# A change to a kernel

A Trainium2 kernel in Tile for eight cores. Each change is traced through the code before it is run; then its result is given, and at the end why.

## The inputs

From the reference program:

~~~python
kernel_name = 'mk_cond_resid_d2_seqx_r2_10ffca'
_drawn_inputs = setup_float32
def setup_float32(seed: int=0):
    np.random.seed(seed)
    _w = jnp.asarray
    def _rec_inputs():
        import jax
        import jax.numpy as jnp
        _rk = jax.random.key(0)
        x = -7.109e-05 + 0.9999 * jax.random.normal(jax.random.fold_in(_rk, 1), (8, 1024, 512), jnp.float32)
        _lenS = 1024 - jax.random.randint(jax.random.fold_in(_rk, 7), (8,), 0, max(1, 1024 // 4) + 1, jnp.int32)
        _lenS2 = 1024 - jax.random.randint(jax.random.fold_in(_rk, 8), (8,), 0, max(1, 1024 // 4) + 1, jnp.int32)
        cond_1024 = -0.00356592 + 0.997978 * jax.random.normal(jax.random.fold_in(_rk, 11), (8, 512), jnp.float32)
        return (x, cond_1024)
    x, cond_1024 = _rec_inputs()
    def _L0_cond_setup():
        import jax, jax.numpy as jnp
        import numpy as np
        import math
        N, T, D, H = (128, 256, 512, 512)
        key = jax.random.key(0)
        k1, k2, k3, k4 = jax.random.split(key, 4)
        x = jax.random.normal(k1, (N, T, D), dtype=jnp.float32)
        h0 = jax.random.normal(k2, (N, H), dtype=jnp.float32)
        Wx = jax.random.normal(k3, (D, H), dtype=jnp.float32) / math.sqrt(D)
        Wh = jax.random.normal(k4, (H, H), dtype=jnp.float32) / math.sqrt(H)
        b = jnp.zeros((H,), dtype=jnp.float32)
        return {'x': x, 'h0': h0, 'Wx': Wx, 'Wh': Wh, 'b': b}
    _L0_cond_all = _L0_cond_setup()
    _L0_cond_in = {k: v for k, v in _L0_cond_all.items() if k in ('Wx', 'Wh', 'b')}
    del _L0_cond_all
    def _L1_cond_setup():
        import jax, jax.numpy as jnp
        import numpy as np
        N, T, D, H = (128, 256, 512, 512)
        key = jax.random.key(0)
        k1, k2, k3, k4 = jax.random.split(key, 4)
        x = jax.random.normal(k1, (N, T, D), dtype=jnp.float32)
        h0 = jax.random.normal(k2, (N, H), dtype=jnp.float32)
        Wx = jax.random.normal(k3, (D, H), dtype=jnp.float32) / np.sqrt(D)
        Wh = jax.random.normal(k4, (H, H), dtype=jnp.float32) / np.sqrt(H)
        b = jnp.zeros((H,), dtype=jnp.float32)
        return {'x': x, 'h0': h0, 'Wx': Wx, 'Wh': Wh, 'b': b}
    _L1_cond_all = _L1_cond_setup()
    _L1_cond_in = {k: v for k, v in _L1_cond_all.items() if k in ('Wx', 'Wh', 'b')}
    del _L1_cond_all
    return {'x': x, 'cond_1024': cond_1024, 'L0_cond_Wx': _L0_cond_in['Wx'], 'L0_cond_Wh': _L0_cond_in['Wh'], 'L0_cond_b': _L0_cond_in['b'], 'L1_cond_Wx': _L1_cond_in['Wx'], 'L1_cond_Wh': _L1_cond_in['Wh'], 'L1_cond_b': _L1_cond_in['b']}
def setup_float32(seed=0):
    import zlib
    import numpy as np
    out = dict(_drawn_inputs(seed))
    spreads = {'L0_cond_b': (0.0, 0.1), 'L1_cond_b': (0.0, 0.1)}
    factors = {}
    for name, (base, spread) in spreads.items():
        noise = np.random.default_rng([zlib.crc32(name.encode()), seed]).standard_normal(out[name].shape)
        drawn = base * np.exp(spread * noise) if base else spread * noise
        out[name] = jnp.asarray(drawn.astype(out[name].dtype))
    for name, factor in factors.items():
        out[name] = (out[name] * factor).astype(out[name].dtype)
    return out
def setup_inputs():
    return {k: jnp.asarray(v).astype(jnp.bfloat16) for k, v in setup_float32(0).items()}
~~~

## The kernel

This version passes the check below.

~~~python
import concourse.bass as bass
import concourse.tile as tile
from concourse import mybir
from concourse.libnrt import PhysicalAddress, get_dma_mask_from_physical, logical_to_physical_core_id
from concourse.masks import make_identity
BF = mybir.dt.bfloat16
F32 = mybir.dt.float32
AF = mybir.ActivationFunctionType
ALU = mybir.AluOpType
ET = mybir.EngineType
T = 1024
D = 512
K = 4
L = 22
C = (T + L - 1) // L
NP = L // 2
CL = T - (C - 1) * L
WARM = (14, 12)
WARMUPS = 6
TOL = D * 2.0 ** -16
W2 = WARM[1]
ORDER = list(range(W2, L)) + list(range(W2))
GROUPS = [(12, 13), (14, 15), (16, 17), (18,), (19,), (20, 21)] + [(j, j + 1) for j in range(0, W2, 2)]
ODD = [g[0] for g in GROUPS if len(g) == 1 and g[0] % 2]
MO = 66
def input_shard_spec():
    return {
        "x": (("core_a", "core_b", "hbm"), None, None),
        "cond_1024": (("core_a", "core_b", "hbm"), None),
    }
def cols(j):
    return C if j < CL else C - 1
def kernel(tc, ins, outs):
    nc = tc.nc
    x = ins["x"][0]
    out = outs[0][:, :, :]
    import contextlib
    st = contextlib.ExitStack()
    with st:
        pool = st.enter_context(tc.sbuf_pool(name="sb", bufs=1))
        wpool = st.enter_context(tc.sbuf_pool(name="warm", bufs=2))
        ps_chain = st.enter_context(tc.psum_pool(name="psc", bufs=1))
        ps_xw = st.enter_context(tc.psum_pool(name="psx", bufs=2))
        ps_tr = st.enter_context(tc.psum_pool(name="pst", bufs=2))
        rows = pool.tile([2 * C, NP, D], BF, name="rows")
        xs = [rows[:, i] for i in range(NP)]
        rows1 = pool.tile([C, NP, D], BF, name="rows1")
        wx = [pool.tile([128, K, D], BF, name=f"wx{l}") for l in range(2)]
        wht = pool.tile([128, 2, K, D], BF, name="wh")
        wh = [wht[:, l] for l in range(2)]
        bT = [pool.tile([128, K], BF, name=f"b{l}") for l in range(2)]
        h0T = pool.tile([128, K], BF, name="h0T")
        def load_x(engs, i, m=1):
            n = cols(2 * i)
            for jj in range(2):
                src = bass.AP(x.tensor, x.offset + (2 * i + jj) * D, [[L * D, n], [2 * D, m], [1, D]])
                engs[jj].dma_start(out=rows[jj * C:jj * C + n, i:i + m], in_=src)
        def load_w(eng, t, name, ks=range(K)):
            src = ins[name].rearrange("(k p) h -> p k h", p=128)
            ks = list(ks)
            eng.dma_start(out=t[:, ks[0]:ks[-1] + 1], in_=src[:, ks[0]:ks[-1] + 1])
        seq = [L - WARM[0] + s for s in range(WARM[0])] + list(range(L - WARM[0]))
        pairs = []
        for j in seq:
            if j // 2 not in pairs:
                pairs.append(j // 2)
        warmer = pool.tile([128, 512], BF, name="warmer")
        ident = pool.tile([128, 128], BF, name="ident")
        ones = pool.tile([128, 128], BF, name="ones")
        nc.vector.memset(warmer[:], 0.0)
        for i in [p for p in pairs if cols(2 * p) < C]:
            nc.vector.memset(rows[:, i], 0.0)
        nc.vector.memset(ones[:], 1.0)
        make_identity(nc, ident[:])
        with tc.manual_schedule(engines={ET.SP, ET.Activation}):
            load_x([nc.sync, nc.scalar], pairs[0])
            load_w(nc.sync, wx[0], "L0_cond_Wx")
            load_x([nc.sync, nc.scalar], pairs[1])
            load_w(nc.scalar, wh[0], "L0_cond_Wh")
            for i, m in ((6, 1), (7, 1), (8, 3), (0, 4)):
                load_x([nc.sync, nc.sync], i, m)
            with nc.allow_non_contiguous_dma(reason="state and bias columns"):
                nc.sync.dma_start(out=h0T[:], in_=ins["cond_1024"][0].rearrange("(k p) -> p k", p=128))
                nc.sync.dma_start(out=bT[1][:], in_=ins["L1_cond_b"].rearrange("(k p) -> p k", p=128))
            load_w(nc.sync, wx[1], "L1_cond_Wx")
            load_w(nc.sync, wh[1], "L1_cond_Wh")
        with nc.allow_non_contiguous_dma(reason="bias columns"):
            nc.gpsimd.dma_start(out=bT[0][:], in_=ins["L0_cond_b"].rearrange("(k p) -> p k", p=128))
        xTt = pool.tile([128, NP, K, 2, C], BF, name="xT")
        xT = [xTt[:, i] for i in range(NP)]
        x2f = pool.tile([128, NP * K * 2 * C + MO], BF, name="x2T")
        nc.gpsimd.memset(x2f[:, NP * K * 2 * C:], 0.0)
        x2Tt = x2f[:, 0:NP * K * 2 * C].rearrange("p (i k j c) -> p i k j c", i=NP, k=K, j=2)
        x2T = [x2Tt[:, i] for i in range(NP)]
        xwt = pool.tile([128, 2, L, K, C], F32, name="xw")
        xw = [[xwt[:, l, j] for j in range(L)] for l in range(2)]
        hTt = pool.tile([128, 2, NP, K, 2, C], BF, name="hT")
        hT = [[hTt[:, l, i] for i in range(NP)] for l in range(2)]
        wend = [pool.tile([128, K, C - l], BF, name=f"wend{l}") for l in range(2)]
        okl = pool.tile([128, 2], F32, name="okl")
        ok_mine = pool.tile([128, 1], F32, name="ok_mine")
        ok_all = pool.tile([128, 8, 1], F32, name="ok_all")
        ok_i = pool.tile([128, 1], mybir.dt.int32, name="ok_i")
        big = pool.tile([2 * C, 7, NP, D], BF, name="big")
        chain = [[ps_chain.tile([128, K, 128], F32, name=f"ch{l}{q}")[:, :, 0:C] for q in range(2)] for l in range(2)]
        def busy(n, w=512):
            for _ in range(n):
                pw = ps_xw.tile([128, 512], F32, name="pw", tag="pxw")
                nc.tensor.matmul(pw[:, 0:w], lhsT=warmer[:, :128], rhs=warmer[:, 0:w], start=True, stop=True)
        pts = {}
        def transposes(i, half):
            if half == 0:
                pts[i] = ps_tr.tile([128, K, 2 * C], BF, name="ptr", tag="pt")
            pt = pts[i]
            for m in (2 * half, 2 * half + 1):
                nc.tensor.transpose(pt[:, m, :], xs[i][:, m * 128:(m + 1) * 128], ident[0:2 * C, 0:2 * C])
            if half == 1:
                nc.vector.tensor_copy(xT[i].rearrange("p k j c -> p k (j c)"), pt[:])
        def xw_unit(l, j, direct=None):
            src = (xT if l == 0 else x2T)[j // 2]
            p = ps_xw.tile([128, K, 128], F32, name="pxw", tag="pxw")
            for m in range(K):
                for k in range(K):
                    nc.tensor.matmul(p[:, m, 0:C], lhsT=wx[l][:, k, m * 128:(m + 1) * 128],
                                     rhs=src[:, k, j % 2], start=(k == 0), stop=(k == K - 1))
            if direct is not None:
                nc.vector.tensor_tensor(out=chain[l][direct % 2][:, :, 1:C], in0=p[:, :, 0:C - 1],
                                        in1=bT[l][:].unsqueeze(2).to_broadcast([128, K, C - 1]), op=ALU.add)
            nc.vector.tensor_tensor(out=xw[l][j], in0=p[:, :, 0:C],
                                    in1=bT[l][:].unsqueeze(2).to_broadcast([128, K, C]), op=ALU.add)
        pxs = {}
        def xw_half(l, i, half):
            if half == 0:
                pxs[l, i] = ps_xw.tile([128, K, 128], F32, name="pxp", tag="pxw")
            p = pxs[l, i][:, :, 0:2 * C]
            src = (xT if l == 0 else x2T)[i]
            for m in (2 * half, 2 * half + 1):
                for k in range(K):
                    nc.tensor.matmul(p[:, m], lhsT=wx[l][:, k, m * 128:(m + 1) * 128],
                                     rhs=src[:, k].rearrange("p j c -> p (j c)"), start=(k == 0), stop=(k == K - 1))
            if half == 1:
                nc.vector.tensor_tensor(out=xwt[:, l, 2 * i:2 * i + 2].rearrange("p j k c -> p k j c"),
                                        in0=p.rearrange("p k (j c) -> p k j c", j=2),
                                        in1=bT[l][:].unsqueeze(2).unsqueeze(3).to_broadcast([128, K, 2, C]), op=ALU.add)
        def add_out(g):
            i, jj = g[0] // 2, slice(g[0] % 2, g[-1] % 2 + 1)
            n = C - 1 if g[0] >= W2 else C
            nc.vector.tensor_tensor(out=x2T[i][:, :, jj, 0:n], in0=x2T[i][:, :, jj, 0:n], in1=hT[1][i][:, :, jj, 0:n],
                                    op=ALU.add)
        def out_rows_unit(g):
            p = ps_tr.tile([2 * C, D], BF, name="pout", tag="pt")
            o = g[0] % 2 * C
            n = MO if o else 2 * C
            for m in range(K):
                a = (g[0] // 2 * K + m) * 2 * C + o
                nc.tensor.transpose(p[0:n, m * 128:(m + 1) * 128], x2f[:, a:a + n], ident[:])
            return p
        def place_rows(g):
            if g[0] in ODD:
                return rows1[:, g[0] // 2]
            return rows[0:len(g) * C, g[0] // 2]
        def save_rows(g, p):
            nc.vector.tensor_copy(place_rows(g), p[0:len(g) * C])
        state = {}
        def place(l, s):
            if l == 0:
                return (L - WARM[0] + s, 0, C - 1) if s < WARM[0] else (s - WARM[0], 0, C)
            return (s, 0, C - 1) if s < L else (s - L, 1, C)
        def seed(l, s):
            j, a, b = place(l, s)
            lo = 1 if l == 0 and s < WARM[0] else 0
            nc.vector.tensor_copy(chain[l][s % 2][:, :, lo:lo + b - a], xw[l][j][:, :, a:b])
        def step(l, s):
            W = WARM[l]
            j, a, b = place(l, s)
            lo = 1 if l == 0 and s < W else 0
            hi = lo + b - a
            bank = chain[l][s % 2]
            if l == 0 and s < W - 1:
                dst = wpool.tile([128, K, C], BF, name="hw", tag="hw")[:, :, lo:hi]
            elif s == W - 1:
                dst = wend[l][:, :, lo:hi]
            else:
                dst = hT[l][j // 2][:, :, j % 2, a:b]
            if l == 0 and s == 0:
                nc.scalar.activation(dst, xw[0][j][:, :, a:b], AF.Tanh)
            else:
                if l == 1 and s == 0:
                    prev, n = h0T[:].unsqueeze(2), 1
                else:
                    prev, n = state[l], hi - lo
                for m in range(K):
                    for k in range(K):
                        nc.tensor.matmul(bank[:, m, lo:lo + n], lhsT=wh[l][:, k, m * 128:(m + 1) * 128],
                                         rhs=prev[:, k], start=False, stop=(k == K - 1), skip_group_check=True)
                nc.scalar.activation(dst, bank[:, :, lo:hi], AF.Tanh)
            if l == 0 and s == W - 1:
                dst = wend[0][:, :, 0:C]
            state[l] = dst
        dchk = [pool.tile([128, K, C - 1 - l], F32, name=f"d{l}") for l in range(2)]
        dsq = [pool.tile([128, K, C - 1 - l], BF, name=f"dd{l}") for l in range(2)]
        def check_diff(l):
            end = hT[0][NP - 1][:, :, 1, 0:C - 1] if l == 0 else hT[1][(W2 - 1) // 2][:, :, (W2 - 1) % 2, 1:C - 1]
            nc.vector.tensor_tensor(out=dchk[l][:], in0=end, in1=wend[l][:, :, 1:C - l], op=ALU.subtract)
        def check_square(l):
            nc.vector.tensor_tensor(out=dsq[l][:], in0=dchk[l][:], in1=dchk[l][:], op=ALU.mult)
        def check_sum(l):
            n = C - 1 - l
            p = ps_tr.tile([128, n], F32, name="pchk", tag="pt")
            for k in range(K):
                nc.tensor.matmul(p[:], lhsT=ones[:], rhs=dsq[l][:, k], start=(k == 0), stop=(k == K - 1))
            le = pool.tile([128, n], F32, name=f"le{l}")
            nc.vector.tensor_scalar(le[:], p[:], TOL, None, op0=ALU.is_le)
            nc.vector.tensor_reduce(out=okl[:, l:l + 1], in_=le[:], axis=mybir.AxisListType.X, op=ALU.min)
        def add_x2(j):
            i, jj = j // 2, j % 2
            nc.vector.tensor_tensor(out=x2T[i][:, :, jj], in0=xT[i][:, :, jj], in1=hT[0][i][:, :, jj], op=ALU.add)
        S1, S2 = WARM[0] + L, WARM[1] + L
        with tc.manual_schedule(engines={ET.PE, ET.Activation, ET.DVE}):
            busy(WARMUPS)
            transposes(pairs[0], 0)
            transposes(pairs[0], 1)
            for l in range(2):
                for q in range(2):
                    nc.tensor.matmul(chain[l][q], lhsT=warmer[:, :128], start=True, stop=True, skip_group_check=True,
                                     rhs=warmer[:, :K * C].rearrange("p (a b) -> p a b", a=K))
            busy(1)
            xw_unit(0, seq[0])
            step(0, 0)
            transposes(pairs[1], 0)
            transposes(pairs[1], 1)
            xw_unit(0, seq[1], direct=1)
            xw_unit(0, seq[2], direct=2)
            ends = {g[-1]: g for g in GROUPS}
            def ended(t):
                return ends.get(ORDER[t - W2]) if t >= W2 else None
            units = iter([(p, h) for p in pairs[4:] for h in range(2)])
            halves = iter([(p, h) for p in pairs[4:] for h in range(2)])
            for s in range(1, S1):
                j = s - WARM[0]
                t = j - 2
                g = ended(t - 1)
                step(0, s)
                if g:
                    add_out(g)
                if s == 1:
                    transposes(pairs[2], 0)
                    transposes(pairs[2], 1)
                if s < 6:
                    xw_unit(0, seq[s + 2])
                else:
                    for _ in range(2 if s in (6, 13, 14) else 1):
                        u = next(units, None)
                        if u is not None:
                            xw_half(0, *u)
                if j >= 0:
                    add_x2(j)
                if j >= 1:
                    xw_unit(1, j - 1)
                if j >= 1:
                    seed(1, j - 1)
                if g:
                    save_rows(g, out_rows_unit(g))
                if s + 2 < S1:
                    seed(0, s + 2)
                if s == 2:
                    transposes(pairs[3], 0)
                    transposes(pairs[3], 1)
                elif s > 2:
                    for _ in range(2 if s in (5, 7, 9) else 1):
                        ph = next(halves, None)
                        if ph is not None:
                            transposes(*ph)
                if s == 4:
                    nc.gpsimd.tensor_copy(wend[0][:, :, 0:1], h0T[:].unsqueeze(2))
                if t >= 0:
                    step(1, t)
                    if t == W2:
                        nc.vector.tensor_copy(hT[1][(W2 - 1) // 2][:, :, (W2 - 1) % 2, 0:1], wend[1][:, :, 0:1])
            xw_unit(1, L - 1)
            for t in range(L - 2, S2):
                g = ended(t - 1)
                step(1, t)
                if t == L - 2:
                    add_out(g)
                    seed(1, t + 1)
                if t + 2 < S2:
                    seed(1, t + 2)
                if not g:
                    busy(1, 256)
                if t == S2 - 1:
                    check_diff(1)
                    check_square(1)
                p = out_rows_unit(g) if g else None
                if ended(t):
                    add_out(ended(t))
                if g:
                    save_rows(g, p)
                if t == L + 3:
                    check_diff(0)
                elif t == L + 5:
                    check_square(0)
                elif t == L + 7:
                    check_sum(0)
            check_sum(1)
            nc.vector.tensor_tensor(out=ok_mine[:], in0=okl[:, 0:1], in1=okl[:, 1:2], op=ALU.min)
            save_rows(GROUPS[-1], out_rows_unit(GROUPS[-1]))
        def out_rows(j, r):
            return bass.AP(out.tensor, out.offset + (r[0] * T + j) * D, [[L * D, cols(j)], [T * D, len(r)], [1, D]])
        def out_own(i, m, jj):
            return bass.AP(out.tensor, out.offset + (2 * i + jj) * D, [[L * D, cols(2 * i)], [2 * D, m], [1, D]])
        with tc.collective(replica_groups=[list(range(8))], shared_outs=[big[:], ok_all[:]], sems=len(GROUPS) + 1) as cc:
            for arm in tc.SwitchCoreId([ET.Pool, ET.SP], n=512):
                rank = arm.logical % 8
                if rank == 0:
                    cc.wait_entry_barrier(synchronizes=[big[:]])
                    inc = 0
                    for r in range(1, 8):
                        src = logical_to_physical_core_id(arm.logical + r, arm.node_id_4)
                        mask = get_dma_mask_from_physical(src, arm.pa.phys)
                        inc += bin(mask).count("1")
                    def send_own(i0, m, jj):
                        n = cols(2 * i0 + jj)
                        src = rows1[0:n] if 2 * i0 + jj in ODD else rows[jj * C:jj * C + n]
                        nc.sync.dma_start(out=out_own(i0, m, jj), in_=src[:, i0:i0 + m])
                    later = {1: (0, 2), 3: (2, 2), 5: (4, 2)}
                    early = [j for g in GROUPS for j in g if j // 2 > 5]
                    for n, (g, sem) in enumerate(zip(GROUPS, cc.sems)):
                        i = g[0] // 2
                        ahead = [j for h in GROUPS[:n + 1] for j in h] + ([GROUPS[n + 1][0]] if n == 2 else [])
                        while early and early[0] in ahead:
                            j = early.pop(0)
                            send_own(j // 2, 1, j % 2)
                        src = big[g[0] % 2 * C:(g[-1] % 2 + 1) * C, :, i, :]
                        cc.wait_inc(sem, inc, acquire=[src])
                        for j in g:
                            p0 = j % 2 * C
                            nc.sync.dma_start(out=out_rows(j, range(1, 8)), in_=big[p0:p0 + cols(j), :, i, :])
                        if i in later and g[-1] % 2:
                            for jj in range(2):
                                send_own(*later[i], jj)
                else:
                    dst = logical_to_physical_core_id(arm.logical - rank, arm.node_id_4)
                    pa = PhysicalAddress.from_phys(dst, arm.node_id_4)
                    mask = get_dma_mask_from_physical(arm.pa.phys, dst)
                    for g, sem in zip(GROUPS, cc.sems):
                        a, b, i = g[0] % 2 * C, (g[-1] % 2 + 1) * C, g[0] // 2
                        cc.remote_dma(big[a:b, rank - 1, i, :], place_rows(g), remote_sem=sem, pid=pa.pnc,
                                      routing_id=pa.rid, dma_engine_mask=mask)
            inc = cc.remote_dma_broadcast_einops(ok_all[:], ok_mine[:], remote_sem=cc.sems[-1], repeat="R p f -> S p R f")
            cc.wait_inc(cc.sems[-1], inc, acquire=[ok_all[:]])
        okm = pool.tile([128, 1], F32, name="okm")
        nc.vector.tensor_reduce(out=okm[:], in_=ok_all[:, :, 0], axis=mybir.AxisListType.X, op=ALU.min)
        nc.vector.tensor_copy(ok_i[:], okm[:])
        ok = nc.values_load(ok_i[0:1, 0:1], min_val=0, max_val=1,
                            skip_runtime_bounds_check_because="an integer made from 0.0 or 1.0")
        with tc.If(ok == 0):
            hb = [pool.tile([128, K], BF, name=f"hb{n}") for n in range(2)]
            pre = pool.tile([128, K], F32, name="pre")
            seqx = pool.tile([128, K], F32, name="seqx")
            nc.vector.tensor_copy(x2Tt, xTt[:])
            with tc.For_i(0, 2, 1) as l:
                nc.vector.tensor_copy(hb[0][:], h0T[:])
                with tc.For_i(0, C, 1) as c:
                    with tc.For_i(0, NP, 1) as i:
                        for jj in range(2):
                            p = ps_tr.tile([128, K], F32, name="pseq", tag="pt")
                            for m in range(K):
                                for k in range(K):
                                    nc.tensor.matmul(p[:, m:m + 1], lhsT=wht[:, bass.ds(l, 1), k, m * 128:(m + 1) * 128].squeeze(1),
                                                     rhs=hb[jj][:, k:k + 1], start=(k == 0), stop=(k == K - 1))
                            nc.vector.tensor_copy(
                                seqx[:].unsqueeze(1),
                                xwt[:, bass.ds(l, 1), bass.ds(2 * i + jj, 1), :, bass.ds(c, 1)].squeeze(4).squeeze(1))
                            nc.vector.tensor_tensor(out=pre[:], in0=p[:], in1=seqx[:], op=ALU.add)
                            nc.scalar.activation(hb[1 - jj][:], pre[:], AF.Tanh)
                            nc.vector.tensor_copy(hTt[:, bass.ds(l, 1), bass.ds(i, 1), :, jj, bass.ds(c, 1)].squeeze(4).squeeze(1),
                                                  hb[1 - jj][:].unsqueeze(1))
                nc.vector.tensor_tensor(out=x2Tt, in0=x2Tt, in1=hTt[:, bass.ds(l, 1)].squeeze(1), op=ALU.add)
                with tc.For_i(0, NP, 1) as i:
                    p = ps_xw.tile([128, K, 128], F32, name="pxwf", tag="pxw")
                    for m in range(K):
                        for k in range(K):
                            nc.tensor.matmul(p[:, m, 0:2 * C], lhsT=wx[1][:, k, m * 128:(m + 1) * 128],
                                             rhs=x2Tt[:, bass.ds(i, 1), k].rearrange("p i j c -> p (i j c)"),
                                             start=(k == 0), stop=(k == K - 1))
                    nc.vector.tensor_tensor(
                        out=xwt[:, 1, bass.ds(2 * i, 2)].rearrange("p j k c -> p k j c"),
                        in0=p[:, :, 0:2 * C].rearrange("p k (j c) -> p k j c", j=2),
                        in1=bT[1][:].unsqueeze(2).unsqueeze(3).to_broadcast([128, K, 2, C]), op=ALU.add)
            with tc.For_i(0, NP, 1) as i:
                p = ps_tr.tile([128, D], BF, name="poutf", tag="pt")[0:2 * C]
                for m in range(K):
                    nc.tensor.transpose(p[:, m * 128:(m + 1) * 128],
                                        x2Tt[:, bass.ds(i, 1), m].rearrange("p i j c -> p (i j c)"), ident[:])
                nc.vector.tensor_copy(rows[:, bass.ds(i, 1)].squeeze(1), p)
            for i0, n in ((0, 4), (4, 4), (8, 3)):
                fb = big[:].rearrange("p r i d -> p (r i d)")[:, 0:8 * n * D].rearrange("p (r f) -> p r f", r=8)
                mine = rows[:, i0:i0 + n].rearrange("p i d -> p (i d)")
                with tc.collective(replica_groups=[list(range(8))], shared_outs=[fb], sems=1) as cf:
                    inc = cf.remote_dma_broadcast_einops(fb, mine, remote_sem=cf.sems[0], repeat="R p f -> S p R f")
                    cf.wait_inc(cf.sems[0], inc, acquire=[fb])
                for j in range(2 * i0, 2 * (i0 + n)):
                    p0 = (j % 2) * C
                    src = fb[p0:p0 + cols(j), :, (j // 2 - i0) * D:(j // 2 - i0 + 1) * D]
                    nc.gpsimd.dma_start(out=out_rows(j, range(8)), in_=src)
~~~

## The check

Each version is built for the chip and then run in the instruction-level simulator with its race detector on. The run must end, and the outputs must be finite and agree with the reference within bounds. A version can fail by a data race, a semaphore race, a deadlock, NaN or inf, wrong values, a read of memory that it has not written, or a refusal by the build. The simulator fills memory that was never written with NaN and refuses most reads of bytes that still belong to an earlier tile. Tile gives a tile its slot at its first write; tiles of one tag take their slots in the order in which the code first writes them, while other ready work may be reordered; a deadlock over slots is found when the kernel is built.

## Change 1, to the kernel above

~~~diff
--- before.py
+++ after.py
@@ -20,7 +20,7 @@
 TOL = D * 2.0 ** -16
 W2 = WARM[1]
 ORDER = list(range(W2, L)) + list(range(W2))
-GROUPS = [(12, 13), (14, 15), (16, 17), (18,), (19,), (20, 21)] + [(j, j + 1) for j in range(0, W2, 2)]
+GROUPS = [(12, 13), (14, 15), (16, 17), (18,), (19,), (20,), (21,), (0,), (1,)] + [(j, j + 1) for j in range(2, W2, 2)]
 ODD = [g[0] for g in GROUPS if len(g) == 1 and g[0] % 2]
 MO = 66
 def input_shard_spec():
~~~

### Trace

1. There is one hunk, the `GROUPS` line. (20, 21) becomes (20,), (21,); (0, 1) becomes (0,), (1,); the pair range starts at 2. `GROUPS` goes from 12 to 14 entries, `sems=len(GROUPS) + 1` from 13 to 15, and `ODD` from [19] to [19, 21, 1]. It touches `add_out`, `out_rows_unit` (tag "pt"), `place_rows`, `rows`, `rows1`, `big`, and the `send_own` choice.

2. Constants: C = 1045 // 22 = 47, CL = 1024 - 46*22 = 12, NP = 11. `cols(j)` is 47 for j < 12, else 46. t = 12..21 carries j = 12..21 and t = 22..33 carries j = 0..11.

3. Does the wider odd window leave `x2f`? For g = (21,), i = 10, m = 3: a = 43*94 + 47 = 4089, end 4155. The tile is 4136 + 66 = 4202 wide and `nc.gpsimd.memset(x2f[:, NP * K * 2 * C:], 0.0)` fills the tail. For g = (1,), m = 3: a = 3*94 + 47 = 329, end 395, so columns 376..394 belong to position 2, filled by `add_x2(2)` long before. `save_rows` copies only `p[0:47]`, so the extra 19 rows go nowhere. In bounds and written.

4. Are the sums complete when a group is transposed? At t=20, `add_out(g)` handles (19,), then `add_out(ended(t))` handles (20,). At t=21 `out_rows_unit((20,))` follows, then `add_out((21,))`; at t=22 (21,) is transposed and (0,) added; at t=23 (0,) is transposed and (1,) added; at t=24 (1,) is transposed. At t=25 g is None, so `busy` runs and (2, 3) is added. Position 0 has column 0 from t=0 and columns 1:47 from `step(1, 22)`, before its add. These sums are right.

5. Could the DVE and PE queues cross? At t=21 the DVE add into x2T[10] j=1 waits for the transposes of (20,), which read all 94 columns. Those transposes are already issued and need only the earlier add and a "pt" slot, freed by an earlier `save_rows`. `check_sum(0)` at t=29 has g = ended(28) = None, so it does not compete with an open `pout`. No cycle appears.

6. Remote side: for (1,), `place_rows` gives `rows1[:, 0]`, 47 partitions, into `big[47:94, rank - 1, 0, :]`. For (0,) it is `rows[0:47, 0]` into `big[0:47, ...]`. Shapes agree, and each group has its own semaphore and the same `inc`. Rank 0 waits with matching `src` slices. Fifteen semaphores are few beside the 256 the Trainium skill gives per NeuronCore; the collective's own limit is not printed.

7. Rank 0's own rows, early part: `early` holds 12..21, each sent with m = 1. For 19 and 21 the source is `rows1[0:46][:, 9:10]` and `[:, 10:11]`, both written by `save_rows`. For 20 it is `rows[0:46, 10:11]`. These agree.

8. Own rows, later part: `later = {1: (0, 2), 3: (2, 2), 5: (4, 2)}`. Group (1,) has i = 0, not a key. Group (2, 3) has i = 1 and an odd end, so `send_own(0, 2, 0)` and `send_own(0, 2, 1)` run. With jj = 0 the test value is 0, not in `ODD`, and `rows[0:47, 0:2]` serves positions 0 and 2. With jj = 1 the test value is 1, now in `ODD`, so `src = rows1[0:n]` and the transfer takes `rows1[0:47, 0:2]`.

9. Does anyone write `rows1[:, 1]`? `place_rows` returns `rows1[:, g[0] // 2]` only for g[0] in [19, 21, 1], that is, indices 9, 10 and 0. Position 3 is the odd half of (2, 3), saved by `place_rows((2, 3))` into `rows[47:94, 1]`. No memset, load or fallback line writes `rows1`. So the DMA reads 47 x 512 bf16 elements that nothing ever wrote and sends them to position 3 of rank 0's output.

10. The other `later` transfers test 2*2+1 = 5 and 2*4+1 = 9, neither in `ODD`, so they read `rows` rightly.

11. The finding of step 9 does not depend on schedule: rank 0 always takes that arm. The first fault is the read of unwritten `rows1[:, 1]`; NaN in the output at positions 3 + 22c would be its consequence. The forecast is a read of never-written memory, with the NaN label as the nearest alternative.

Verdict before the run: it reads memory that it has not written, or goes out of bounds (chance of passing: 3 in 100).

### Result

The version read memory that it had not written, or went out of bounds.

~~~text
concourse.bass_interp.WorkerFailure: Worker process crashed during simulation: 1 (exit code 1)
Worker 1 raised RuntimeError: Attempt to read data for sbuf tensor rows1_110 (id: 7) accessed memory that's partially uninitialized
~~~

## Trying a fix

Step 9 already found this. The message's `rows1` is the source of `send_own(0, 2, 1)`: the `in ODD` test looks only at position 1, yet the slice `rows1[0:47, 0:2]` also covers index 1, which nothing writes. Index 0 is written, hence "partially uninitialized". Position 3 lies in `rows[47:94, 1]`.

~~~diff
--- before.py
+++ after.py
@@ -321,4 +321,8 @@
                         inc += bin(mask).count("1")
                     def send_own(i0, m, jj):
+                        if m > 1 and any(2 * (i0 + q) + jj in ODD for q in range(m)):
+                            for q in range(m):
+                                send_own(i0 + q, 1, jj)
+                            return
                         n = cols(2 * i0 + jj)
                         src = rows1[0:n] if 2 * i0 + jj in ODD else rows[jj * C:jj * C + n]
~~~

A multi-position transfer that contains an odd single is now sent one position at a time, so position 1 reads `rows1[0:47, 0:1]` and position 3 reads `rows[47:94, 1:2]`, both saved. Only one transfer is split, which adds one DMA on rank 0; the others keep their shape. The build already accepted the fifteen semaphores. What remains is a race or ordering fault among the new groups that the early stop hid, though steps 4 to 6 hold. Chance of passing: 90 in 100.

The patched version passed the check.

The run confirms that the split ends the unwritten read, and it shows no second fault among the fourteen groups; the patched version was not run on a chip. The patch cures the fault: position 3 now comes from `rows`, where it was saved. All of the `GROUPS` change stays. It gives up one joined transfer, the one for positions 1 and 3, and the `ODD` scan covers every other joined `send_own` call; a call with `m` = 1 skips the scan and needs none.

## Why change 1 failed

The rule is in the code of `send_own`: the source is chosen by testing only the first position of a transfer, `2 * i0 + jj in ODD`, while `src[:, i0:i0 + m]` takes m positions. The choice is right only if all m positions lie in the same tile.

In the passing kernel `ODD` was [19], which is sent alone, so no joined transfer was mixed.

A chip would give a wrong output (not run): by the code, stale SBUF bytes would go to positions 3 + 22c of rank 0's part of the output.

The trace in hindsight. The forecast was right. Steps 8 and 9 decided it: "in `ODD`, so `src = rows1[0:n]`", followed by the search for a writer, which finds none. The numbers that hold on a recount are 14 groups, 15 semaphores, C = 47, 4089 to 4155 inside 4202, 329 to 395, and test values 5 and 9 outside `ODD`.

Step 6 left open the collective's own semaphore limit; the patched version keeps the same `GROUPS` line, so the build and simulator accept 15. Its pass also covers the wider transposes and the queue order of steps 3 to 5, in the simulator only. The NaN named in step 11 was not seen, since the read itself was refused.

To carry over. When a change moves some items to another buffer, check every transfer that covers several items but chooses its source by testing only the first one.
